# A change to a kernel

A Trainium2 kernel in raw Bass. Each change is traced through the code before it is run; then its result is given, and at the end why.

## The inputs

From the reference program:

~~~python
kernel_name = 'mk_xattn_ffn_d1_seqx_r4_1bff6b'
~~~

The reference program's inputs, by name, type and shape:

~~~text
x: float32 [4, 512, 512]
ctx_2048: float32 [4, 512, 512]
L0_xattn_Wq: float32 [512, 512]
L0_xattn_Wk: float32 [512, 512]
L0_xattn_Wv: float32 [512, 512]
L0_ffn_Wr: float32 [512, 7]
L0_ffn_br: float32 [7]
L0_ffn_gate_bias: float32 [7]
L0_ffn_Wup: float32 [7, 512, 512]
L0_ffn_bup: float32 [7, 512]
L0_ffn_Wgate: float32 [7, 512, 512]
L0_ffn_bgate: float32 [7, 512]
L0_ffn_Wdown: float32 [7, 512, 512]
L0_ffn_bdown: float32 [7, 512]
L0_ffn_Wsu: float32 [512, 512]
L0_ffn_bsu: float32 [512]
L0_ffn_Wsg: float32 [512, 512]
L0_ffn_bsg: float32 [512]
L0_ffn_Wsd: float32 [512, 512]
L0_ffn_bsd: float32 [512]
~~~

## The kernel

This version passes the check below. Parts that the changes do not touch are left out, as marked.

~~~python
from contextlib import ExitStack
import concourse.bass as bass
from concourse import mybir
FP32 = mybir.dt.float32
FP32R = mybir.dt.float32r
ALU = mybir.AluOpType
ACT = mybir.ActivationFunctionType
AX = mybir.AxisListType
P = 128
def moe_layer(nc, x, x_t, ctx_t, wq_t, wk_t, wv_t, w_all, b_up_gate, b_down, w_router, b_router, gate_bias, xn_dram,
              out):
    TOKENS, D = x.shape
    BATCH = ctx_t.shape[0]
    SEQ = TOKENS // BATCH
    CTX = ctx_t.shape[3]
    DC = D // P
    HD = 16
    TILES = TOKENS // P
    BT = SEQ // P
    MT = CTX // P
    GROUPS = D // P
    HEADS = D // HD
    QUADS = 4
    UNITS = BATCH * GROUPS
# ... lines 25 to 27 left out
    EARLY = 2
    WIDE = xn_dram.shape[1]
    with ExitStack() as ctx:
        att = ExitStack()
        def sem(name):
            return ctx.enter_context(nc.semaphore(name))
        def sb(name, shape, dt=FP32):
            return ctx.enter_context(nc.sbuf_tensor(name, shape, dt))
        def asb(name, shape, dt=FP32):
            return att.enter_context(nc.sbuf_tensor(name, shape, dt))
        def ps(name, shape):
            return att.enter_context(nc.psum_tensor(name, shape, FP32))
# ... lines 40 to 43 left out
        x_sb = sb("x_sb", [P, TILES, D])
        ident = sb("ident", [P, P])
        raw_loaded = [sem(f"raw_loaded{m}") for m in range(3)]
# ... lines 47 to 54 left out
        wq_hi, wq_lo = (asb(n, [P, GROUPS, DC, P], FP32R) for n in ("wq_hi", "wq_lo"))
        wk_hi, wk_lo = (asb(n, [P, GROUPS, DC, P], FP32R) for n in ("wk_hi", "wk_lo"))
        wv_hi, wv_lo = (asb(n, [P, DC, D], FP32R) for n in ("wv_hi", "wv_lo"))
        ctx_hi, ctx_lo = (asb(n, [P, DC, CTX], FP32R) for n in ("ctx_hi", "ctx_lo"))
        mv = asb("mv", [P, BT, 2])
        with ExitStack() as shared:
            q_raw, k_raw = (shared.enter_context(nc.sbuf_tensor(n, [P, EARLY, DC, P], FP32)) for n in ("q_raw", "k_raw"))
            v_raw = shared.enter_context(nc.sbuf_tensor("v_raw", [P, DC, D], FP32))
        probs = asb("probs", [P, 2, QUADS, SEQ])
        with ExitStack() as shared:
            q_raw2, k_raw2 = (shared.enter_context(nc.sbuf_tensor(n, [P, GROUPS - EARLY, DC, P], FP32))
                              for n in ("q_raw2", "k_raw2"))
# ... lines 67 to 71 left out
        eps = asb("eps", [P, SEQ])
# ... lines 73 to 79 left out
        wmean = o_sb[:].rearrange("p (g n) -> p g n", n=P)
        lower, sign = asb("lower", [P, 1]), asb("sign", [P, 1])
        scores = ps("scores", [P, QUADS, SEQ])
        o_ps = ps("o_ps", [P, SEQ])
        bank_a, bank_b = ps("bank_a", [P, 512]), ps("bank_b", [P, 512])
        tr = ps("tr", [P, 512])
# ... lines 86 to 93 stand in the diff
        w_high, w_split = sem("w_high"), sem("w_split")
        n2_ready, n2_stored = sem("n2_ready"), [sem("n2_stored0"), sem("n2_stored1")]
        ident_zero, ident_set, blocks_set, masks_set = (
            sem(n) for n in ("ident_zero", "ident_set", "blocks_set", "masks_set"))
        ones_set, zeros_set, y_filled = sem("ones_set"), sem("zeros_set"), sem("y_filled")
        power_set, mean_ready, rsqrt_ready = sem("power_set"), sem("mean_ready"), sem("rsqrt_ready")
        var_known = sem("var_known")
        xt_high, xt_split = sem("xt_high"), sem("xt_split")
        first_v, v_ready = sem("first_v"), sem("v_ready")
        a_ready, a_free = sem("a_ready"), sem("a_free")
        b_ready, b_free = sem("b_ready"), sem("b_free")
        tr_ready, tr_free = sem("tr_ready"), sem("tr_free")
        sqq_done, sqk_done = sem("sqq_done"), sem("sqk_done")
        ssq_ready, ssk_ready = sem("ssq_ready"), sem("ssk_ready")
        rq_ready, rk_ready = sem("rq_ready"), sem("rk_ready")
        r2q_ready, r2k_ready = sem("r2q_ready"), sem("r2k_ready")
        norm_done, q_stacked, k_stacked = sem("norm_done"), sem("q_stacked"), sem("k_stacked")
        sc_ready, p_ready, pv_done, o_evac = (sem(n) for n in ("sc_ready", "p_ready", "pv_done", "o_evac"))
        dve_step, act_step = sem("dve_step"), sem("act_step")
        passed = sem("passed")
        block = att.enter_context(nc.Block())
        def bcast(v, n):
            return v.rearrange("(a n) -> a n", a=1).to_broadcast([P, n])
        W_AT = {w: n for n, w in enumerate(("k0", "q0", "v", "k1", "q1", "q2", "k2", "q3", "k3"))}
        def batch_of(u):
            b, g = divmod(u, GROUPS)
# ... lines 120 to 126 stand in the diff
                if bank == "a":
                    order += [("v", b + 1, 2 * g - 3)] * (more and g >= 2)
                    order += [("k", u + 2)] * ahead
                elif bank == "b":
                    order += [("v", b + 1, 2 * g - 4)] * (more and g >= 2) + [("q", u + 2)] * ahead
                else:
                    order += [("l", b - 1, 2)] * (behind and g == 3) + [("eps", b + 1)] * (more and g == 2)
                    order += [("out", u - 1, 1)] * (u > 0)
                    order += [("sum_k", u + 1)] * (u + 1 < UNITS)
# ... lines 136 to 138 left out
                    order += [("gates", b - 1, 0)] * (behind and g == 2) + [("sum_q", u + 2)] * ahead
            if bank == "tr":
                order.append(("out", UNITS - 1, 1))
            return {use: n for n, use in enumerate(order)}
        A_AT, B_AT, TR_AT = uses("a"), uses("b"), uses("tr")
# ... lines 144 to 148 left out
        def _(pool):
            nc.gpsimd.memset(ident[:], 0.0).then_inc(ident_zero, 1)
            nc.gpsimd.memset(power[:], -0.5).then_inc(power_set, 1)
            pool.wait_ge(ident_zero, 1)
            nc.gpsimd.affine_select(out=ident[:], in_=ident[:], compare_op=ALU.not_equal, fill=1.0, base=0,
# ... lines 154 to 158 left out
            nc.gpsimd.memset(share, 1.0 / D).then_inc(share_set, 1)
# ... lines 160 to 177 left out
            def norm2(b, i):
                if i == 0:
                    pool.wait_ge(rsqrt_ready, b + 1)
                    pool.wait_ge(xt_split, BT)
                if b or i >= 2:
                    pool.wait_ge(n2_stored[i % 2], 16 * (2 * b + i // 2))
# ... lines 184 to 199 stand in the diff
                    root2_q(u + 1)
                    root2_k(u + 1)
                if behind and g == 1:
                    root(b - 1, 1)
                    norm2(b - 1, 0)
# ... lines 205 to 210 left out
                    nc.gpsimd.memset(v_sb[1][:, :, :, HD:], 1.0).then_inc(ones_set, 1)
        @block.sync
        def _(sp):
            x_v = x.rearrange("(t p) d -> p t d", p=P)
            def load_context(b):
# ... lines 216 to 228 stand in the diff
            sp.dma_start(q_raw2[:], wq_t[:, EARLY:]).then_inc(w_loaded["q2"], 16)
            sp.dma_start(k_raw2[:], wk_t[:, EARLY:]).then_inc(w_loaded["k2"], 16)
            sp.dma_start(wr[:], w_router).then_inc(r_loaded, 16)
            sp.dma_start(brt[:], bcast(b_router, ER)).then_inc(r_loaded, 16)
            sp.dma_start(gbt[:], bcast(gate_bias, ER)).then_inc(r_loaded, 16)
            sp.dma_start(x_sb[:, BT:, :], x_v[:, BT:, :]).then_inc(x_rest, 16)
# ... lines 235 to 240 left out
            zeros = xt2[:, 1].rearrange("p c n -> p (c n)").unsqueeze(1)
            for rows, width in ((xn_dram, D), (out, D), (xn_dram[:, D:], WIDE - D)):
                spare = rows[TOKENS:, 0:width].rearrange("(s p) d -> p s d", p=P)
                sp.dma_start(spare, zeros[:, :, 0:width].to_broadcast([P, 2, width])).then_inc(y_filled, 16)
# ... lines 245 to 272 left out
        def _(pe):
            used = {"a": 0, "b": 0, "tr": 0}
            def begin(bank, at, use, free):
                assert at[use] == used[bank], (bank, use)
                used[bank] += 1
                if at[use]:
                    pe.wait_ge(free, at[use])
            def scored(u, s):
# ... lines 281 to 286 left out
                else:
                    pe.wait_ge(v_ready, MT - 1)
                    pe.wait_ge(wmean_read, 1)
                for part in (k_hi, k_lo):
                    for j in range(QUADS):
                        rows = slice(32 * j, 32 * j + 32)
                        last = nc.tensor.matmul(scores[:, j, :], part[rows, u % 2, ab, mt * P:(mt + 1) * P],
                                                q_st[rows, u % 2, ab, :], start=(part is k_hi), stop=(part is k_lo),
                                                skip_group_check=True)
                last.then_inc(sc_ready, 1)
            def weighed(t):
                u, s = divmod(t, STEPS)
                b, g = divmod(u, GROUPS)
# ... lines 300 to 305 left out
                for j in range(QUADS):
                    head = g * (P // HD) + 2 * j + ab
                    last = nc.tensor.matmul(o_ps[32 * j:32 * j + HD + 1, :], v_sb[b % 2][:, mt, head, :],
                                            probs[:, t % 2, j, :], start=(mt == 0), stop=(mt == MT - 1),
                                            skip_group_check=True)
                last.then_inc(pv_done, 1)
            def three(at, stat, mov, first, last):
                for a, b in ((0, 0), (0, 1), (1, 0)):
                    ins = nc.tensor.matmul(at, stat[a], mov[b], start=(first and a + b == 0), stop=(last and a == 1),
                                           skip_group_check=True)
                return ins
            TURNS = [(c, a, b) for c in range(DC) for a, b in ((0, 0), (0, 1), (1, 0))]
            def q_turns(u, first, end):
                g = u % GROUPS
# ... lines 320 to 322 left out
                for c, a, b in TURNS[first:end]:
                    if g == 0 and a + b == 0:
                        pe.wait_ge(xt_split, u // GROUPS * DC + c + 1)
                    last = nc.tensor.matmul(bank_b[:], (wq_hi, wq_lo)[a][:, g, c, :], (xt_hi, xt_lo)[b][:, c, :],
                                            start=(c == 0 and a + b == 0), stop=(c == DC - 1 and a == 1),
                                            skip_group_check=True)
                if end == len(TURNS):
                    last.then_inc(b_ready, 1)
            def k_turns(u, first, end):
                g = u % GROUPS
                if first == 0:
                    begin("a", A_AT, ("k", u), a_free)
                    pe.wait_ge(w_split, W_AT[f"k{g}"] + 1)
                    if u:
                        pe.wait_ge(ctx_split, (u // GROUPS + 1) * MT)
                for c, a, b in TURNS[first:end]:
                    if u == 0 and a + b == 0:
                        pe.wait_ge(ctx_split, c + 1)
                    last = nc.tensor.matmul(bank_a[:], (wk_hi, wk_lo)[a][:, g, c, :], (ctx_hi, ctx_lo)[b][:, c, :],
                                            start=(c == 0 and a + b == 0), stop=(c == DC - 1 and a == 1),
                                            skip_group_check=True)
                if end == len(TURNS):
                    last.then_inc(a_ready, 1)
            def v_all(at, b, mt):
                pe.wait_ge(w_split, W_AT["v"] + 1)
                pe.wait_ge(ctx_split, b * MT + mt + 1 if b else MT)
                keys = slice(mt * P, (mt + 1) * P)
                for c in range(DC):
                    last = three(at, (ctx_hi[:, c, keys], ctx_lo[:, c, keys]), (wv_hi[:, c, :], wv_lo[:, c, :]),
                                 c == 0, c == DC - 1)
                return last
            def sum_q(u):
                begin("tr", TR_AT, ("sum_q", u), tr_free)
                pe.wait_ge(sqq_done, u + 1)
                nc.tensor.matmul(tr[:], blocks[:], sq[:], start=True, stop=True).then_inc(tr_ready, 1)
            def sum_k(u):
                begin("tr", TR_AT, ("sum_k", u), tr_free)
                pe.wait_ge(sqk_done, u + 1)
                nc.tensor.matmul(tr[:], blocks[:], sq[:], start=True, stop=True).then_inc(tr_ready, 1)
            def out_transposes(u, ab):
                begin("tr", TR_AT, ("out", u, ab), tr_free)
                pe.wait_ge(o_evac, 2 * u + ab + 1)
                for t in range(BT):
                    last = nc.tensor.transpose(tr[:, t * P:(t + 1) * P], o_sb[:, t * P:(t + 1) * P], ident[:])
                last.then_inc(tr_ready, 1)
            def four_transposes(at, src):
                for c in range(DC):
                    last = nc.tensor.transpose(at[:, c * P:(c + 1) * P], src[:, c * P:(c + 1) * P], ident[:])
                return last
            def eps_rows(b):
                begin("tr", TR_AT, ("eps", b), tr_free)
                pe.wait_ge(var_known, b + 1)
                for t in range(BT):
                    last = nc.tensor.matmul(tr[:, t * P:(t + 1) * P], mv[:, t, 1:2].to_broadcast([P, P]), ident[:],
                                            start=True, stop=True, skip_group_check=True)
                last.then_inc(tr_ready, 1)
            def weight_means(groups):
                for g in groups:
                    raw = q_raw[:, g] if g < EARLY else q_raw2[:, g - EARLY]
                    for c in range(DC):
                        last = nc.tensor.matmul(scores[:, 2, g * P:(g + 1) * P], share, raw[:, c, :], start=(c == 0),
                                                stop=(c == DC - 1), skip_group_check=True)
                last.then_inc(wmean_ready, 1)
            def norm2_transposes(b, i):
                begin("tr", TR_AT, ("l", b, i), tr_free)
                pe.wait_ge(n2_ready, tile_of(b, i) + 1)
                four_transposes(tr, xn[:, 2 + i % 2, :]).then_inc(tr_ready, 1)
            def gates(b, i):
                begin("tr", TR_AT, ("gates", b, i), tr_free)
                pe.wait_ge(tr_free, TR_AT["l", b, i + 1] + 1)
                for t in range(2):
                    for c in range(DC):
                        last = nc.tensor.matmul(tr[:, t * ER:(t + 1) * ER], xt2[:, t, c, :], wr[:, c, :],
                                                start=(c == 0), stop=(c == DC - 1), skip_group_check=True)
                last.then_inc(tr_ready, 1)
            def between(u, s):
                b, g, more, behind = batch_of(u)
                ahead = u + 2 < UNITS
                if u == 0 and s == 0:
                    q_turns(1, 0, 12)
                    k_turns(1, 0, K_TURNS[s][1])
                    sum_q(1)
                elif s in (0, 1) and u + 1 < UNITS:
                    k_turns(u + 1, *K_TURNS[s])
                if s == 0:
                    if behind and g == 3:
                        norm2_transposes(b - 1, 2)
                    if more and g == 2:
                        eps_rows(b + 1)
                elif s == 1 and u:
                    out_transposes(u - 1, 1)
                elif s == 2:
# ... lines 415 to 418 left out
                    if u + 1 < UNITS:
                        sum_k(u + 1)
# ... lines 421 to 441 left out
                elif s == 7 and ahead:
                    k_turns(u + 2, *K_TURNS[s])
                    sum_q(u + 2)
            def after(u, s):
                b, g, more, behind = batch_of(u)
                if s == 6 and more and g >= 1:
# ... lines 448 to 455 stand in the diff
            weight_means((0,))
# ... lines 457 to 469 stand in the diff
            for u in range(UNITS):
                for s in range(STEPS):
                    scored(u, s)
                    between(u, s)
                    if u or s:
# ... lines 475 to 480 left out
        def _(act):
            def high(name, dst, src, g):
                act.wait_ge(w_loaded[name], 16)
                nc.scalar.activation(dst, src, ACT.Copy).then_inc(w_high, 1)
            def x_high(b, c):
                if b:
                    act.wait_ge(xt_loaded[c % 2], 16 * (2 * b - 1 + c // 2))
                    if c == 0:
                        act.wait_ge(b_ready, B_AT["q", b * GROUPS - 1] + 1)
                else:
                    act.wait_ge(xt_first[c // 2], 16)
                nc.scalar.activation(xt_hi[:, c, :], xn[:, c % 2 if b else c, :], ACT.Copy).then_inc(xt_high, 1)
            def square_q(u):
                act.wait_ge(b_ready, B_AT["q", u] + 1)
                act.wait_ge(tr_ready, TR_AT["sum_k", max(u - 1, 0)] + 1 if u != 1 else TR_AT["sum_q", 0] + 1)
                nc.scalar.activation(sq[:], bank_b[:], ACT.Square).then_inc(sqq_done, 1)
            def square_k(u):
                act.wait_ge(a_ready, A_AT["k", u] + 1)
                if u:
                    act.wait_ge(tr_ready, TR_AT["sum_q", u] + 1)
# ... lines 501 to 518 left out
                nc.scalar.activation(r0[:], r0[:], ACT.Exp, scale=-0.5).then_inc(rq_ready, 1)
            def root_k(u):
                logged()
                nc.scalar.activation(r0[:], r0[:], ACT.Exp, scale=-0.5).then_inc(rk_ready, 1)
            def group_out(u, ab):
                n = 2 * u + ab
# ... lines 525 to 530 stand in the diff
                nxt = u + 1 < UNITS
                if s == 0:
                    if u and nxt:
                        log_q(u + 1)
                elif s == 1:
# ... lines 536 to 542 left out
                elif s == 2:
                    if nxt:
                        square_k(u + 1)
                    if more and g == 2:
                        for mt in (2, 3):
                            keys = slice(mt * P, (mt + 1) * P)
                            nc.scalar.activation(ctx_hi[:, :, keys], ctx_raw[:, :, keys], ACT.Copy).then_inc(ctx_high, 1)
# ... lines 550 to 563 left out
            def first_v_out(n, mt):
                act.wait_ge(first_v, n)
                nc.scalar.copy(v_sb[0][:, mt, :, 0:HD], scores[:, mt, :].rearrange("p (h d) -> p h d", d=HD))\
                  .then_inc(v_ready, 1)
            nc.scalar.preload_act_table_set("natural_log_exp_and_others")
            high("k0", wk_hi[:, 0], k_raw[:, 0], 0)
# ... lines 570 to 595 stand in the diff
                for s in range(STEPS):
                    t = STEPS * u + s
                    before_exp(u, s)
                    act.wait_ge(sc_ready, t + 1)
                    if t > 1:
# ... lines 601 to 603 left out
                    nc.scalar.activation(probs[:, t % 2], scores[:], ACT.Exp).then_inc(p_ready, 1)
            group_out(UNITS - 1, 1)
        @block.vector
        def _(dve):
# ... lines 608 to 610 left out
            def done(ins):
                steps[0] += 1
                ins.then_inc(dve_step, 1)
                dve.wait_ge(dve_step, steps[0])
# ... lines 615 to 618 left out
            def stat(tile, to):
                done(nc.vector.bn_stats(stats[:], x_sb[:, tile, :]))
                done(nc.vector.bn_aggr(to, stats[:]))
            def ask_roots(of, half):
                nc.vector.tensor_scalar(mean_sq[:, half], of[:, :, 1], LN_EPS, None, ALU.add).then_inc(mean_ready, 1)
            def ask_eps():
                dve.sem_inc(var_known)
            def weight_low(name, lo, raw, hi, wait=True):
                assert W_AT[name] == split_count[0] - (split_count[0] > 2)
                split_count[0] += 1
# ... lines 629 to 638 stand in the diff
            def context_low(mt):
                keys = slice(mt * P, (mt + 1) * P)
                nc.vector.tensor_tensor(ctx_lo[:, :, keys], ctx_raw[:, :, keys], ctx_hi[:, :, keys].bitcast(FP32),
                                        ALU.subtract).then_inc(ctx_split, 1)
            def context_split(b, mt):
                if mt == 0:
                    dve.wait_ge(ctx_loaded, 16 * (b + 1))
                    dve.wait_ge(a_ready, A_AT["k", b * GROUPS - 1] + 1)
                keys = slice(mt * P, (mt + 1) * P)
# ... lines 648 to 652 left out
            def x_low(b, c, high):
                raw = xn[:, c % 2 if b else c, :]
                dve.wait_ge(xt_high, high)
                nc.vector.tensor_tensor(xt_lo[:, c, :], raw, xt_hi[:, c, :].bitcast(FP32), ALU.subtract)\
                  .then_inc(xt_split, 1)
            def x_split(b, c):
                dve.wait_ge(xt_loaded[c % 2], 16 * (2 * b - 1 + c // 2))
                raw = xn[:, c % 2, :]
                done(nc.vector.tensor_copy(xt_hi[:, c, :], raw))
                nc.vector.tensor_tensor(xt_lo[:, c, :], raw, xt_hi[:, c, :].bitcast(FP32), ALU.subtract)\
                  .then_inc(xt_split, 1)
            def eps_out(b):
                take_tr(("eps", b))
                done(nc.vector.tensor_scalar(eps[:], tr[:], HD * RMS_EPS, HD * RMS_EPS * LN_EPS, ALU.mult, ALU.add))
                dve.sem_inc(tr_free)
            def norm2_out(b, i):
# ... lines 669 to 671 left out
                nc.vector.tensor_copy(xt2[:, i % 2], tr[:].rearrange("p (c n) -> p c n", c=DC)).then_inc(tr_free, 1)
            def gates_out(b, i):
                take_tr(("gates", b, i))
                t = tile_of(b, i)
                nc.vector.tensor_tensor(gate[:, t:t + 2, :], tr[:, 0:2 * ER].rearrange("p (t e) -> p t e", e=ER),
                                        brt[:].unsqueeze(1).to_broadcast([P, 2, ER]), ALU.add).then_inc(tr_free, 1)
            def v_out(b, mt):
# ... lines 679 to 685 left out
                dve.sem_inc(free)
                dve.sem_inc(v_ready)
            def sums_q(u):
                take_tr(("sum_q", u))
                done(nc.vector.tensor_tensor(ssq[:], tr[:], eps[:], ALU.add))
                dve.sem_inc(tr_free)
                dve.sem_inc(ssq_ready)
            def sums_k(u):
                take_tr(("sum_k", u))
                done(nc.vector.tensor_scalar(ssk[:], tr[:], HD * RMS_EPS, None, ALU.add))
                dve.sem_inc(tr_free)
                dve.sem_inc(ssk_ready)
# ... lines 698 to 706 left out
            def newton_q(u):
                dve.wait_ge(r2q_ready, u + 1)
                dve.wait_ge(b_free, B_AT["q", u] + 1)
                newton(qn, ssq)
                dve.wait_ge(norm_done, 2 * u + 1 if u else 2)
# ... lines 712 to 716 left out
            def twin_read(then):
                if stacked:
                    dve.wait_ge(stacked[-1], stacked.count(stacked[-1]))
                stacked.append(then)
            def stack_q(u, ab):
                twin_read(q_stacked)
                done(nc.vector.stream_shuffle(twin[:], qn[:], (UPPER_TWICE, LOWER_TWICE)[ab]))
                at = q_st[:, u % 2, ab, :]
                done(nc.vector.tensor_copy(at, twin[:]))
                nc.vector.scalar_tensor_tensor(at, twin[:], lower[:, 0:1], at.bitcast(FP32),
                                               ALU.mult, ALU.subtract).then_inc(q_stacked, 1)
            def stack_k(u, ab):
                twin_read(k_stacked)
                done(nc.vector.stream_shuffle(twin[:], kn[:], (UPPER_TWICE, LOWER_TWICE)[ab]))
                hi = k_hi[:, u % 2, ab, :]
                done(nc.vector.tensor_scalar(hi, twin[:], sign[:, 0:1], None, ALU.mult))
                nc.vector.scalar_tensor_tensor(k_lo[:, u % 2, ab, :], twin[:], sign[:, 0:1], hi.bitcast(FP32),
                                               ALU.mult, ALU.subtract).then_inc(k_stacked, 1)
            def finalize(u, ab):
                b, g = divmod(u, GROUPS)
                take_tr(("out", u, ab))
                o_t = tr[:].rearrange("p (t j d) -> p t j d", t=BT, d=32)
                done(nc.vector.reciprocal(rec[:], o_t[:, :, :, HD]))
                done(nc.vector.tensor_tensor(o_n[:], o_t[:, :, :, 0:HD],
                                             rec[:].unsqueeze(3).to_broadcast([P, BT, QUADS, HD]), ALU.mult))
                dve.sem_inc(tr_free)
                xs = x_sb[:, b * BT:(b + 1) * BT, g * P:(g + 1) * P]\
                    .rearrange("p t (j h d) -> p t j h d", h=2, d=HD)[:, :, :, ab, :]
                done(nc.vector.tensor_tensor(xs, xs, o_n[:], ALU.add))
            def step(u, s):
                b, g, more, behind = batch_of(u)
                nxt = u + 1 < UNITS
                coming = 1 if u == 0 else b + 2 if g == GROUPS - 1 else BATCH
                def stat1(i):
                    if coming < BATCH:
                        if u == 0 and i == 0:
                            dve.wait_ge(x_rest, 16)
                        stat(tile_of(coming, i), mv[:, i, :])
                if s == 0:
                    if more and g == 2:
                        eps_out(b + 1)
                    if u:
                        stack_q(u, 1)
                    else:
                        sums_q(1)
                elif s == 1:
                    if behind and g == 3:
                        norm2_out(b - 1, 2)
                    if more and g == 2:
                        context_split(b + 1, 0)
                    if nxt:
                        first_root_q(u + 1)
# ... lines 769 to 774 stand in the diff
                        context_split(b + 1, 1)
                    if u == 0:
                        v_out(0, 2)
                    if more and g >= 2:
                        v_out(b + 1, 2 * g - 4)
# ... lines 780 to 783 left out
                    if more and g == 2:
                        x_low(b + 1, 3, DC + 2 * (b + 1))
                    stat1(0)
                    stat1(1)
                    if behind and g == 1:
                        stat(tile_of(b - 1, 2), mv2[:, 2, :])
# ... lines 790 to 795 stand in the diff
                    if behind and g == 0:
                        stat(tile_of(b - 1, 0), mv2[:, 0, :])
                    if behind and g == 1:
                        stat(tile_of(b - 1, 3), mv2[:, 3, :])
                        ask_roots(mv2, 1)
                elif s == 4:
# ... lines 802 to 805 left out
                    if nxt:
                        first_root_k(u + 1)
                        stack_q(u + 1, 0)
                    if u < 2:
                        weight_split(f"k{u + EARLY}", wk_hi[:, u + EARLY], wk_lo[:, u + EARLY], k_raw2[:, u])
# ... lines 811 to 820 left out
                elif s == 6:
                    if more and g == 1:
                        x_low(b + 1, 0, DC + 2 * b + 1)
                        x_split(b + 1, 1)
                    if nxt:
                        stack_k(u + 1, 0)
                    stat1(3)
                    if coming < BATCH:
                        ask_eps()
                    if behind and g == 0:
                        stat(tile_of(b - 1, 1), mv2[:, 1, :])
                else:
# ... lines 833 to 836 left out
                    if nxt:
                        stack_k(u + 1, 1)
                    if more and g == 1:
                        x_split(b + 1, 2)
            def context_low_chunk(c):
                dve.wait_ge(ctx_high, c + 1)
                nc.vector.tensor_tensor(ctx_lo[:, c, :], ctx_raw[:, c, :], ctx_hi[:, c, :].bitcast(FP32), ALU.subtract)\
                  .then_inc(ctx_split, 1)
            nc.vector.memset(o_ps[:], 0.0).then_inc(masks_set, 1)
            dve.wait_ge(blocks_set, 3)
# ... lines 847 to 872 stand in the diff
                low = nc.vector.tensor_tensor(wv_lo[:, two, :], v_raw[:, two, :], wv_hi[:, two, :].bitcast(FP32),
# ... lines 874 to 888 stand in the diff
                for s in range(STEPS):
                    step(u, s)
            finalize(UNITS - 1, 1)
        att.close()
        TS = 2 * P
# ... lines 894 to 914 left out
        before = sb("before", [P, P])
# ... lines 916 to 930 left out
        def two_banks(name):
            return ctx.enter_context(nc.psum_tensor(name, [P, 2, 2, TS], FP32))
        xt_ps, u_ps, z_ps, y_ps = two_banks("xt_ps"), two_banks("u_ps"), two_banks("z_ps"), two_banks("y_ps")
        y_v = y_ps[:].rearrange("p j a n -> p j (a n)")
        b_loaded = [sem("b_loaded0"), sem("b_loaded1")]
        var_ready, rstd_ready, gates_read = sem("var_ready"), sem("rstd_ready"), sem("gates_read")
        t2_ready, t2_done, gate_part, sel_ready, exp_ready = (
            sem(n) for n in ("t2_ready", "t2_done", "gate_part", "sel_ready", "exp_ready"))
        iota_set, before_set, picked_ready, window_ready, window_read = (
            sem(n) for n in ("iota_set", "before_set", "picked_ready", "window_ready", "window_read"))
        start_ready, hots_ready, table_ready, index_ready = (
            sem(n) for n in ("start_ready", "hots_ready", "table_ready", "index_ready"))
        xg_first = sem("xg_first")
        xg_loaded, xt_ready, xh_done, xl_done = (sem(n) for n in ("xg_loaded", "xt_ready", "xh_done", "xl_done"))
        u_ready, uh_done, ul_done, z_ready, s_done = (
            sem(n) for n in ("u_ready", "uh_done", "ul_done", "z_ready", "s_done"))
        g_done, gh_done, gl_done, y_ready, y_done = (
            sem(n) for n in ("g_done", "gh_done", "gl_done", "y_ready", "y_done"))
        y_scaled, y_stored, hi_done, lo_done = (sem(n) for n in ("y_scaled", "y_stored", "hi_done", "lo_done"))
        row_saved, row_moved, dense_ready, dense_stored, target_ready = (
            sem(n) for n in ("row_saved", "row_moved", "dense_ready", "dense_stored", "target_ready"))
        added, out_stored, dve2 = sem("added"), sem("out_stored"), sem("dve2")
        block2 = ctx.enter_context(nc.Block())
        def routed(engine, head, tile, first_tile=None):
# ... lines 955 to 973 left out
        def _(sp):
# ... lines 975 to 978 left out
            def load_biases(j, par):
                sp.dma_start(b_ug[:, par], b_up_gate[bass.ds(j, 1)].rearrange("a p m c -> p (a m) c"))\
                  .then_inc(b_loaded[par], 16)
                sp.dma_start(bd[:, par, :], b_down[bass.ds(j, 1), :].to_broadcast([P, D])).then_inc(b_loaded[par], 16)
# ... lines 983 to 992 left out
            for t in range(2 * NA):
                sp.wait_ge(added, t + 1)
                sp.dma_start(out.rearrange("(t p) d -> p t d", p=P)[:, t, :], x_sb[:, t, :]).then_inc(out_stored, 16)
# ... lines 996 to 1014 left out
            sp.sem_inc(passed)
        @block2.gpsimd
        def _(pool):
# ... lines 1018 to 1022 left out
            def gather(n):
# ... lines 1024 to 1031 left out
                pool.sem_inc(passed)
# ... lines 1033 to 1037 left out
            def scatter(n):
                nc.gpsimd.tensor_copy(target[:], table[:, bass.ds((n - NA + 1) * 2, 2)]).then_inc(target_ready, 1)
                pool.wait_ge(target_ready, n - NA + 2)
                pool.sem_inc(passed)
                for h in range(2):
                    pool.wait_ge(y_scaled, (n - NA + 1) * 2 + (h + 1))
                    pool.sem_inc(passed)
# ... lines 1045 to 1049 left out
                pool.sem_inc(passed)
# ... lines 1051 to 1071 left out
        def _(pe):
            def norm_transposes(t):
# ... lines 1074 to 1078 left out
                bank = xt_ps[:, t % 2].rearrange("p a n -> p (a n)")
                for c in range(DC):
                    last = nc.tensor.transpose(bank[:, c * P:(c + 1) * P], y_sb[:, t % 2, c * P:(c + 1) * P], ident[:])
# ... lines 1082 to 1089 left out
            def three(out_ps, stat, mov, first, last):
                for a, b in ((0, 0), (0, 1), (1, 0)):
                    ins = nc.tensor.matmul(out_ps, stat[a], mov[b], start=(first and a + b == 0),
                                           stop=(last and a == 1), skip_group_check=True)
                return ins
            def x_transposes(n):
# ... lines 1096 to 1099 left out
                for b in range(2):
                    for a in range(2):
                        c = 2 * b + a
                        for h in range(2):
                            last = nc.tensor.transpose(xt_ps[:, b, a, h * P:(h + 1) * P],
                                                       xg[:, h, c * P:(c + 1) * P], ident[:])
                    last.then_inc(xt_ready, 1)
            def prefixes(n):
# ... lines 1108 to 1111 left out
                nc.tensor.matmul(at, before[:], picked[:], start=True, stop=False, skip_group_check=True)
                for t in range(TILES):
                    behind = [P, TILES - t, ER]
                    last = nc.tensor.matmul(at[:, t + 1:, :], ones[:], picked[:, t:t + 1, :].to_broadcast(behind),
                                            start=False, stop=(t == TILES - 1), skip_group_check=True)
# ... lines 1117 to 1125 left out
            def tile(n, par, j=0, ahead=None, behind_up=None, windows=0):
# ... lines 1127 to 1131 left out
                for b in range(2):
# ... lines 1133 to 1136 left out
                    for c in range(DC):
                        for a in range(2):
                            cols = slice((2 * b + a) * P, (2 * b + a + 1) * P)
# ... lines 1140 to 1147 left out
                for b in range(2):
# ... lines 1149 to 1152 left out
                    for c in range(DC):
                        if b == 0:
                            pe.wait_ge(ul_done, n * 4 + (c + 1))
                        for a in range(2):
                            cols = slice((2 * b + a) * P, (2 * b + a + 1) * P)
# ... lines 1158 to 1166 left out
                for c in range(DC):
                    pe.wait_ge(gl_done, n * 4 + (c + 1))
                    for h in range(2):
                        rows = slice(h * P, (h + 1) * P)
# ... lines 1171 to 1174 left out
            def idle_products(count):
                for _ in range(count):
                    nc.tensor.matmul(y_v[:, 0, 0:P], ident[:], ident[:], start=True, stop=True, skip_group_check=True)
# ... lines 1178 to 1195 left out
            def head(j, par, nth, first):
                pe.wait_ge(lo_done, j * 6 + 6)
                pe.sem_inc(passed)
            routed(pe, head, tile)
        @block2.scalar
        def _(act):
            def split(j, par, m, halves=(0, 1)):
                act.wait_ge(raw_loaded[m], j * 16 + 16)
                for h in halves:
                    two = slice(2 * h, 2 * h + 2)
                    nc.scalar.activation(w_sb[:, par, 0, m, two], w_raw[:, m, two], ACT.Copy).then_inc(hi_done, 1)
            def x_high(n):
                for b in range(2):
                    act.wait_ge(xt_ready, n * 2 + (b + 1))
                    nc.scalar.activation(x_hi[:, 2 * b:2 * b + 2, :], xt_ps[:, b], ACT.Copy).then_inc(xh_done, 1)
# ... lines 1211 to 1263 left out
        def _(dve):
            steps = [0]
            def done(ins):
                steps[0] += 1
                ins.then_inc(dve2, 1)
                dve.wait_ge(dve2, steps[0])
            def split(j, par, m, halves=(0, 1)):
                for h in halves:
                    two = slice(2 * h, 2 * h + 2)
                    dve.wait_ge(hi_done, j * 6 + (2 * m + h + 1))
                    nc.vector.tensor_tensor(w_sb[:, par, 1, m, two], w_raw[:, m, two],
                                            w_sb[:, par, 0, m, two].bitcast(FP32), ALU.subtract).then_inc(lo_done, 1)
            def splits(j, par, ms):
                return lambda: [split(j, par, m) for m in ms]
            def x_low(n):
                for b in range(2):
                    dve.wait_ge(xh_done, n * 2 + (b + 1))
                    two = slice(2 * b, 2 * b + 2)
                    nc.vector.tensor_tensor(x_lo[:, two, :], xt_ps[:, b], x_hi[:, two, :].bitcast(FP32), ALU.subtract)\
                      .then_inc(xl_done, 1)
            last_batch = TILES - BT
            for t in range(BT):
                done(nc.vector.bn_stats(stats[:], x_sb[:, last_batch + t, :]))
# ... lines 1287 to 1289 left out
            x_low(0)
            dve.wait_ge(rstd_ready, 1)
            def norm(t):
                nc.vector.tensor_scalar(y_sb[:, t % 2, :], x_sb[:, last_batch + t, :], mv2[:, t, 0:1],
                                        rsqrt[:, 0, t:t + 1], ALU.subtract, ALU.mult).then_inc(n2_ready, 1)
# ... lines 1295 to 1297 left out
            def last_gates():
# ... lines 1299 to 1310 left out
                nc.vector.tensor_tensor(gate[:, last_batch:, :], gates, brt[:].unsqueeze(1)
                                        .to_broadcast([P, BT, ER]), ALU.add).then_inc(gates_read, 1)
            def begin_choice():
# ... lines 1314 to 1322 left out
                done(nc.vector.tensor_tensor(biased[:], gate[:], gbt[:].unsqueeze(1).to_broadcast(whole), ALU.add))
            def choose(k):
                done(nc.vector.tensor_reduce(top[:], biased[:], axis=AX.X, op=ALU.max))
                done(nc.vector.tensor_tensor(key[:], biased[:], top[:].unsqueeze(2).to_broadcast(whole), ALU.is_equal))
                done(nc.vector.tensor_tensor(key[:], key[:], order[:].unsqueeze(1).to_broadcast(whole), ALU.mult))
                done(nc.vector.tensor_reduce(top[:], key[:], axis=AX.X, op=ALU.max))
                done(nc.vector.tensor_tensor(hot[:, k], key[:], top[:].unsqueeze(2).to_broadcast(whole), ALU.is_equal))
# ... lines 1330 to 1334 left out
            def chosen():
                nc.vector.tensor_tensor(picked[:, 0:TILES, :], hot[:, 0], hot[:, 1], ALU.add).then_inc(picked_ready, 1)
                done(nc.vector.tensor_tensor(top[:], prob[:, 0, :], prob[:, 1, :], ALU.max))
                nc.vector.tensor_tensor(prob[:], prob[:], top[:].unsqueeze(1).to_broadcast(both), ALU.subtract)\
                  .then_inc(sel_ready, 1)
            def probabilities():
# ... lines 1341 to 1343 left out
                done(nc.vector.tensor_tensor(prob[:], prob[:], top[:].unsqueeze(1).to_broadcast(both), ALU.mult))
# ... lines 1345 to 1400 left out
            def tile(n, par, j=0, x_tile=None, during_u=None, before_x=None, during_z=None, during_y=None):
# ... lines 1402 to 1418 left out
                for c in range(DC):
# ... lines 1420 to 1426 left out
                    nc.vector.tensor_tensor(g_lo[:, c, :], g_sb[:, c, :], g_hi[:, c, :].bitcast(FP32),
                                            ALU.subtract).then_inc(gl_done, 1)
                if during_y:
                    during_y()
                if x_tile is None:
                    dve.wait_ge(y_stored, (n - NA + 1) * 32)
                    dve.sem_inc(passed)
# ... lines 1434 to 1444 left out
                if x_tile is None or n == NA - 1:
# ... lines 1446 to 1451 left out
                    if x_tile is not None:
                        dve.sem_inc(y_scaled)
                        dve.sem_inc(y_scaled)
                    dve.wait_ge(row_moved, n - NA + 2)
                    dve.sem_inc(passed)
# ... lines 1457 to 1471 left out
            def head(j, par, nth, first):
                dve.wait_ge(b_loaded[par], nth * 32 + 32)
                dve.sem_inc(passed)
# ... lines 1475 to 1524 left out
~~~

## The check

Each version is built for the chip and then run in the instruction-level simulator with its race detector on. The run must end, and the outputs must be finite and agree with the reference within bounds. A version can fail by a data race, a semaphore race, a deadlock, NaN or inf, wrong values, a read of memory that it has not written, or a refusal by the build. The simulator fills memory that was never written with NaN and refuses most reads of bytes that still belong to an earlier tile.

## Change 1, to the kernel above

~~~diff
--- before.py
+++ after.py
@@ -86,8 +86,8 @@
         x_first = [sem(f"x_first{t}") for t in range(2)]
         xt_first = [sem(f"xt_first{t}") for t in range(2)]
         xt_loaded = [sem(f"xt_loaded{t}") for t in range(2)]
-        share_set, wmean_ready, wmean_read, q0_centred, q_centred = (
-            sem(n) for n in ("share_set", "wmean_ready", "wmean_read", "q0_centred", "q_centred"))
+        share_set, wmean_ready, wmean_read, q_centred = (
+            sem(n) for n in ("share_set", "wmean_ready", "wmean_read", "q_centred"))
         x_rest, r_loaded = sem("x_rest"), sem("r_loaded")
         w_loaded = {n: sem(f"w_loaded_{n}") for n in ("k0", "q0", "v", "k1", "q1", "k2", "q2")}
         ctx_loaded, ctx_high, ctx_split = sem("ctx_loaded"), sem("ctx_high"), sem("ctx_split")
@@ -120,7 +120,7 @@
             return b, g, b + 1 < BATCH, b >= 1
         def uses(bank):
             order = {"a": [("k", 0), ("k", 1)], "b": [("q", 0), ("q", 1), ("v", 0, 2)],
-                     "tr": [("sum_k", 0), ("eps", 0), ("sum_q", 0), ("sum_q", 1)]}[bank]
+                     "tr": [("eps", 0), ("sum_k", 0), ("sum_q", 0), ("sum_q", 1)]}[bank]
             for u in range(UNITS):
                 b, g, more, behind = batch_of(u)
                 ahead = u + 2 < UNITS
@@ -184,16 +184,9 @@
                     pool.wait_ge(tr_ready, TR_AT["l", b if i >= 2 else b - 1, (i + 2) % 4] + 1)
                 nc.gpsimd.tensor_scalar(xn[:, 2 + i % 2, :], x_sb[:, tile_of(b, i), :], mv2[:, i, 0:1],
                                         rsqrt[:, 1, i:i + 1], ALU.subtract, ALU.mult).then_inc(n2_ready, 1)
-            def centre(g, raw):
-                nc.gpsimd.tensor_tensor(raw, raw, wmean[:, g, :].unsqueeze(1).to_broadcast([P, DC, P]), ALU.subtract)\
-                  .then_inc(q_centred, 1)
             nc.gpsimd.memset(xt2[:, 1], 0.0).then_inc(zeros_set, 1)
             root2_k(0)
             root2_q(0)
-            pool.wait_ge(wmean_read, 1)
-            centre(1, q_raw[:, 1])
-            for g in range(EARLY, GROUPS):
-                centre(g, q_raw2[:, g - EARLY])
             for u in range(UNITS):
                 b, g, more, behind = batch_of(u)
                 if u + 1 < UNITS:
@@ -216,13 +209,13 @@
                 sp.dma_start(ctx_raw[:], ctx_t[b]).then_inc(ctx_loaded, 16)
             def load_x(b, c):
                 sp.dma_start(xn[:, c % 2, :], x_t[b, :, c]).then_inc(xt_loaded[c % 2], 16)
+            for h in range(2):
+                sp.dma_start(x_sb[:, 2 * h:2 * h + 2, :], x_v[:, 2 * h:2 * h + 2, :]).then_inc(x_first[h], 16)
             sp.dma_start(k_raw[:, 0], wk_t[:, 0]).then_inc(w_loaded["k0"], 16)
             load_context(0)
             sp.dma_start(q_raw[:, 0], wq_t[:, 0]).then_inc(w_loaded["q0"], 16)
             for h in range(2):
                 sp.dma_start(xn[:, 2 * h:2 * h + 2, :], x_t[0, :, 2 * h:2 * h + 2]).then_inc(xt_first[h], 16)
-            for h in range(2):
-                sp.dma_start(x_sb[:, 2 * h:2 * h + 2, :], x_v[:, 2 * h:2 * h + 2, :]).then_inc(x_first[h], 16)
             sp.dma_start(v_raw[:], wv_t).then_inc(w_loaded["v"], 16)
             sp.dma_start(q_raw[:, 1], wq_t[:, 1]).then_inc(w_loaded["q1"], 16)
             sp.dma_start(k_raw[:, 1], wk_t[:, 1]).then_inc(w_loaded["k1"], 16)
@@ -448,8 +441,12 @@
                     k_turns(u + 2, *K_TURNS[s])
             pe.wait_ge(ident_set, 1)
             pe.wait_ge(blocks_set, 3)
-            for _ in range(14):
-                nc.tensor.matmul(tr[:, 0:P], ident[:], ident[:], start=True, stop=True, skip_group_check=True)
+            def unread(count):
+                for _ in range(count):
+                    nc.tensor.matmul(scores[:, 3, 0:P], ident[:], ident[:], start=True, stop=True, skip_group_check=True)
+            unread(20)
+            eps_rows(0)
+            unread(8)
             k_turns(0, 0, 6)
             pe.wait_ge(share_set, 1)
             pe.wait_ge(w_loaded["q0"], 16)
@@ -457,13 +454,12 @@
             k_turns(0, 6, 12)
             sum_k(0)
             q_turns(0, 0, 12)
-            eps_rows(0)
+            sum_q(0)
             v_all(scores[:, 0, :], 0, 0).then_inc(first_v, 1)
-            sum_q(0)
             v_all(scores[:, 1, :], 0, 1).then_inc(first_v, 1)
             pe.wait_ge(w_loaded["q1"], 16)
             pe.wait_ge(w_loaded["q2"], 16)
-            pe.wait_ge(q0_centred, 1)
+            pe.wait_ge(q_centred, 1)
             weight_means((1, 2, 3))
             v_all(scores[:, 3, :], 0, 3).then_inc(first_v, 1)
             pe.wait_ge(r_loaded, 48)
@@ -525,6 +521,8 @@
                 act.wait_ge(pv_done, (n + 1) * MT)
                 if n:
                     act.wait_ge(tr_ready, TR_AT["out", (n - 1) // 2, (n - 1) % 2] + 1)
+                else:
+                    act.wait_ge(q_centred, GROUPS)
                 nc.scalar.copy(o_sb[:], o_ps[:]).then_inc(o_evac, 1)
             def before_exp(u, s):
                 b, g, more, behind = batch_of(u)
@@ -570,26 +568,25 @@
             act.wait_ge(ctx_loaded, 16)
             for c in range(DC):
                 nc.scalar.activation(ctx_hi[:, c, :], ctx_raw[:, c, :], ACT.Copy).then_inc(ctx_high, 1)
-            act.wait_ge(q0_centred, 1)
+            act.wait_ge(q_centred, 1)
             high("q0", wq_hi[:, 0], q_raw[:, 0], 0)
             square_k(0)
             for c in range(DC):
                 x_high(0, c)
             log_k(0)
             root_k(0)
+            act.wait_ge(w_loaded["v"], 16)
+            nc.scalar.activation(wv_hi[:, 0:2, :], v_raw[:, 0:2, :], ACT.Copy).then_inc(w_high, 1)
             square_q(0)
-            act.wait_ge(w_loaded["v"], 16)
-            for h in range(2):
-                two = slice(2 * h, 2 * h + 2)
-                nc.scalar.activation(wv_hi[:, two, :], v_raw[:, two, :], ACT.Copy).then_inc(w_high, 1)
-            first_v_out(1, 0)
+            nc.scalar.activation(wv_hi[:, 2:4, :], v_raw[:, 2:4, :], ACT.Copy).then_inc(w_high, 1)
             log_q(0)
             root_q(0)
+            first_v_out(1, 0)
+            high("k1", wk_hi[:, 1], k_raw[:, 1], 1)
             first_v_out(2, 1)
             act.wait_ge(wmean_ready, 2)
-            nc.scalar.copy(wmean[:, 1:], scores[:, 2, P:].rearrange("p (g n) -> p g n", n=P)).then_inc(wmean_read, 1)
-            high("k1", wk_hi[:, 1], k_raw[:, 1], 1)
-            act.wait_ge(q_centred, 1)
+            act.wait_ge(q_centred, 2)
+            nc.scalar.copy(wmean[:, 2:], scores[:, 2, 2 * P:].rearrange("p (g n) -> p g n", n=P)).then_inc(wmean_read, 1)
             high("q1", wq_hi[:, 1], q_raw[:, 1], 1)
             first_v_out(3, 3)
             for u in range(UNITS):
@@ -629,10 +626,14 @@
                 if wait:
                     dve.wait_ge(w_high, split_count[0])
                 nc.vector.tensor_tensor(lo, raw, hi.bitcast(FP32), ALU.subtract).then_inc(w_split, 1)
+            def centre_later(g):
+                raw = q_raw2[:, g - EARLY]
+                dve.wait_ge(wmean_read, 1)
+                done(nc.vector.tensor_tensor(raw, raw, wmean[:, g, :].unsqueeze(1).to_broadcast([P, DC, P]),
+                                             ALU.subtract))
+                dve.sem_inc(q_centred)
             def weight_split(name, hi, lo, raw):
-                if name[0] == "q":
-                    dve.wait_ge(q_centred, int(name[1]))
-                else:
+                if name[0] == "k":
                     dve.wait_ge(w_loaded["k2"], 16)
                 done(nc.vector.tensor_copy(hi, raw))
                 weight_low(name, lo, raw, hi, wait=False)
@@ -769,6 +770,8 @@
                     if u:
                         finalize(u - 1, 1)
                 elif s == 2:
+                    if u == 0:
+                        centre_later(2)
                     if u < 2:
                         weight_split(f"q{u + EARLY}", wq_hi[:, u + EARLY], wq_lo[:, u + EARLY], q_raw2[:, u])
                     if more and g == 2:
@@ -790,6 +793,8 @@
                 elif s == 3:
                     if nxt:
                         newton_q(u + 1)
+                    if u == 0:
+                        centre_later(3)
                     if more and g == 2:
                         context_split(b + 1, 3)
                     stat1(2)
@@ -847,26 +852,28 @@
             done(nc.vector.tensor_reduce(lower[:], blocks[:].rearrange("p (j n) -> p j n", n=32)[:, :, HD],
                                          axis=AX.X, op=ALU.add))
             done(nc.vector.tensor_scalar(sign[:], lower[:], 2.0, -1.0, ALU.mult, ALU.add))
+            def centre(g):
+                dve.wait_ge(wmean_ready, g + 1)
+                nc.vector.tensor_tensor(q_raw[:, g], q_raw[:, g],
+                                        scores[:, 2, g * P:(g + 1) * P].unsqueeze(1).to_broadcast([P, DC, P]),
+                                        ALU.subtract).then_inc(q_centred, 1)
+            for h in range(2):
+                dve.wait_ge(x_first[h], 16)
+                for t in (2 * h, 2 * h + 1):
+                    stat(t, mv[:, t, :])
+            ask_eps()
             weight_low("k0", wk_lo[:, 0], k_raw[:, 0], wk_hi[:, 0])
+            eps_out(0)
             for c in range(DC):
                 context_low_chunk(c)
-            dve.wait_ge(wmean_ready, 1)
-            nc.vector.tensor_tensor(q_raw[:, 0], q_raw[:, 0],
-                                    scores[:, 2, 0:P].unsqueeze(1).to_broadcast([P, DC, P]), ALU.subtract)\
-              .then_inc(q0_centred, 1)
+            centre(0)
             weight_low("q0", wq_lo[:, 0], q_raw[:, 0], wq_hi[:, 0])
             x_low(0, 0, 1)
+            x_low(0, 1, 2)
             sums_k(0)
-            for c in range(1, DC):
-                x_low(0, c, c + 1)
-            dve.wait_ge(x_first[0], 16)
-            stat(0, mv[:, 0, :])
-            stat(1, mv[:, 1, :])
+            x_low(0, 2, 3)
+            x_low(0, 3, 4)
             first_root_k(0)
-            dve.wait_ge(x_first[1], 16)
-            stat(2, mv[:, 2, :])
-            stat(3, mv[:, 3, :])
-            ask_eps()
             for h in range(2):
                 two = slice(2 * h, 2 * h + 2)
                 dve.wait_ge(w_high, 2 + h + 1)
@@ -874,15 +881,15 @@
                                               ALU.subtract)
             low.then_inc(w_split, 1)
             split_count[0] += 2
-            eps_out(0)
             newton_k(0)
             sums_q(0)
             stack_k(0, 0)
             first_root_q(0)
+            weight_low("k1", wk_lo[:, 1], k_raw[:, 1], wk_hi[:, 1])
+            newton_q(0)
+            centre(1)
+            stack_q(0, 0)
             stack_k(0, 1)
-            newton_q(0)
-            stack_q(0, 0)
-            weight_low("k1", wk_lo[:, 1], k_raw[:, 1], wk_hi[:, 1])
             weight_low("q1", wq_lo[:, 1], q_raw[:, 1], wq_hi[:, 1])
             stack_q(0, 1)
             for u in range(UNITS):
~~~

### Trace

1. The hunks in order.
- Semaphore `q0_centred` goes and `q_centred` stays.
- The `tr` order becomes eps 0, sum_k 0, sum_q 0, sum_q 1.
- GpSimd loses `centre` and its `wmean_read` wait.
- The two `x_first` DMAs move to the front of the SP queue.
- PE: the warm-up goes to `scores[:, 3, 0:P]`, `eps_rows(0)` moves forward, `sum_q(0)` comes before the first `v_all`, and the wait becomes `q_centred >= 1`.
- ACT: `group_out(0,0)` waits `q_centred >= 4`. The wv, square_q, log_q, k1 and wmean pieces are reordered, and only `wmean[:, 2:]` is copied.
- DVE: `centre_later` is called at u=0, s=2 and s=3. `weight_split` loses its q wait. In the prologue, stats and eps come first, `centre(0)` and `centre(1)` read PSUM, and `stack_q(0,0)` precedes `stack_k(0,1)`.

2. Do the `tr` turns agree with the code? PE calls `eps_rows(0)` with used=0, `sum_k(0)` with 1, `sum_q(0)` with 2 and `sum_q(1)` with 3. TR_AT gives 0, 1, 2, 3, so the assertion in `begin` holds. `eps_rows(0)` has no tr_free wait, and nothing earlier now writes `tr`. `sum_k(0)` waits tr_free 1 from `eps_out(0)`. `sum_q(0)` waits tr_free 2 from `sums_k(0)`. `square_q(0)` waits tr_ready `TR_AT["sum_k", 0] + 1` = 2, so `sq` has been read by sum_k before ACT rewrites it.

3. Could the start deadlock around eps? DVE waits x_first[0] and x_first[1] (SP has no waits ahead of them), runs four stats each closed by `done`, then `ask_eps()`. PE finishes 20 unread products, waits var_known 1 and writes `tr`. DVE needs w_high 1 for k0; ACT gives it after w_loaded k0. `eps_out(0)` then finds tr_ready 1. PE's `k_turns(0,0,6)` needs w_split 1 and ctx_split 2; DVE supplies w_split 1 before eps_out and ctx_split 2 after it. This link moves.

4. The rest of the prologue.
- PE `weight_means((0,))` gives wmean_ready 1. DVE `centre(0)` gives q_centred 1. ACT `high("q0")` gives w_high 2. DVE takes low q0.
- ACT `square_k(0)` needs a_ready from PE's turns 6 to 12, which need only ctx_split 4. Then come four x_high.
- DVE x_low 1 and 2, then `sums_k(0)`. This needs PE sum_k, which needs sqk_done 1, issued before the x_high. x_low 3 and 4 follow.
- ACT log_k waits for the k sums that DVE has posted. root_k is then free, and so is `first_root_k(0)`.
- ACT posts w_high 3, then square_q, which needs b_ready. PE q_turns needs xt_split 4, already on its way. Then w_high 4. DVE waits 3 and 4 in turn.
- PE sum_q runs before v_all, with tr_free 2 and sqq_done 1 both available. DVE `sums_q(0)` follows newton_k, and ACT log_q and root_q follow that.
- ACT `first_v_out(1,0)` needs first_v 1, and v_all needs w_split 3, posted before newton_k. ACT k1 gives w_high 5, which DVE takes.

No cycle appears. GpSimd has root2_k(0) then root2_q(0), the order in which DVE asks.

5. Weight counters. ACT posts k0=1, q0=2, v=3 and 4, k1=5, q1=6. DVE's split_count at k1 is 4, and 4-1=3 equals W_AT k1. At q1 it is 5, giving 4. At q2 it is 6, giving 5. The assertions hold, and the wait for q1 is w_high 6.

6. Is PSUM bank `scores[:, 2]` shared safely? (SEQ=512, one bank per quad.) PE writes groups 1 to 3 after q_centred 1, so centre(0)'s read is over. DVE `centre(1)` waits wmean_ready 2. ACT would be a second reader of the bank; the Trainium skill's PSUM page says two engines on one bank and quadrant collide, read against read included. ACT has `act.wait_ge(q_centred, 2)` before its copy, which closes it. PE meanwhile writes bank 3, and ACT `first_v_out(2,1)` reads bank 1. scored(0,0) overwrites bank 2 after v_ready 3 and wmean_read 1; wmean_read follows q_centred 2, so centre(1)'s read is covered too.

7. The unread products write bank 3 early. The only later user is `v_all(scores[:, 3, :], 0, 3)` on the same PE queue, starting with start=True. No printed line of another engine reads that bank before first_v 3.

8. Is `centre(1)` legal and ordered? One PSUM input and one SBUF input, fp32 out to SBUF. The PSUM page allows one tensor input from PSUM. The q_raw[:, 1] load is covered by PE's w_loaded q1 wait ahead of weight_means. The in-place write follows the PE reads through wmean_ready 2. ACT reads it after q_centred 2; DVE's own low q1 waits w_high 6, which follows that. Same-engine read-after-write on DVE needs a semaphore, and this chain is one.

9. Groups 2 and 3. `wmean[:, 2:]` is [P,2,128], matching `scores[:, 2, 2 * P:]`. centre_later(2) waits wmean_read 1, ends in `done`, and precedes weight_split q2 in the same step. centre_later(3) runs at s=3, and q3 is split at u=1, s=2. The q_raw2 load is covered by PE's w_loaded q2 wait, then wmean_ready 2, ACT and wmean_read. Dropping the wait in weight_split is therefore covered.

10. `wmean` is `o_sb`. Can group_out(0,0) overwrite it first? The q_centred posts are centre 0, centre 1, later 2, later 3, so 4 = GROUPS; the wait is met only after both reads finish. Can it hang? group_out(0,0) needs pv_done 4, so it belongs after the fourth exp; its exact step is left out. centre_later(3) sits behind newton_q(1), ahead of DVE's step 4. The roots for newton_q(1) come from early ACT steps, partly unseen. No printed line makes DVE steps 0 to 3 wait on group_out.

11. q_centred as a semaphore: every increment is on DVE in program order. PE's and ACT's `>= 1` waits come before increment 2 can occur, since that needs wmean_ready 2 from PE. Increment 3 follows wmean_read, hence ACT's `>= 2`.

12. The stack reorder. twin_read waits on the last stacker's semaphore at its count: k 1 before stack_q(0,0), q 1 before stack_k(0,1), k 2 before stack_q(0,1). `kn` must survive newton_q(0). Its call is `newton(qn, ssq)`; the body is left out, and the printed arguments do not name kn. qn is complete after the norm_done wait of 2.

13. Exp(0) writes `probs`, allocated after the released q_raw, k_raw and v_raw (4+4+8 KiB against 16 KiB), so low q1 must finish first. The guard is among left-out lines near `if t > 1`. Before the change, low k1 and q1 came after stack_q(0,0) and before stack_q(0,1). Now they come still no later than stack_q(0,1), and k1 earlier. Any wait on w_split or on q_stacked 2 keeps covering them.

14. `mv` and `eps`: mv is next written by stat1(0) at u=0, s=2, after eps_out(0), which follows PE's read. eps is complete through `done` before sums_q(0). var_known stays at one post per batch.

15. Weighing: no printed line yields a fault. The riskiest new access is the DVE read of scores bank 2 in centre(1) beside ACT's read of it, closed by `act.wait_ge(q_centred, 2)`. Next is wmean inside o_sb, closed by `act.wait_ge(q_centred, GROUPS)`. The residue is unseen: newton's scratch and the guard of exp(0). The forecast is a pass.

Verdict before the run: it passes the check (chance of passing: 86 in 100).

### Result

The version passed the check. It also gave the right result on a Trainium2 chip.

## Why change 1 passed

A near version failed with a data race:

~~~text
PsumBankConflict: PSUM bank conflict (core 0): Activation READ(scores) and the earlier DVE READ(scores) both use PSUM bank 2, partitions 0-31, and nothing orders them: the earlier instruction is DVE instruction #41 and engine Activation is only synchronized with DVE instructions through #30.
Prior Instruction I-4217 : DVE TensorTensor wait:S[wmean_ready]>=2 out=[dt.float32@q_raw_set+512:[[1024, 128], [1, 512]]] in=[dt.float32@q_raw_set+512:[[1024, 128], [1, 512]], dt.float32@scores_set+1152:[[2048, 128], [0, 4], [1, 128]]] op=AluOpType.subtract  update:S[q_centred]++1
[cut]
~~~

From that version to this one (the hunks that bear on the fault; 4 others are left out):

~~~diff
--- before.py
+++ after.py
@@ -584,6 +586,6 @@
             first_v_out(2, 1)
             act.wait_ge(wmean_ready, 2)
+            act.wait_ge(q_centred, 2)
             nc.scalar.copy(wmean[:, 2:], scores[:, 2, 2 * P:].rearrange("p (g n) -> p g n", n=P)).then_inc(wmean_read, 1)
-            act.wait_ge(q_centred, 2)
             high("q1", wq_hi[:, 1], q_raw[:, 1], 1)
             first_v_out(3, 3)
@@ -881,6 +888,6 @@
             weight_low("k1", wk_lo[:, 1], k_raw[:, 1], wk_hi[:, 1])
             newton_q(0)
+            centre(1)
             stack_q(0, 0)
-            centre(1)
             stack_k(0, 1)
             weight_low("q1", wq_lo[:, 1], q_raw[:, 1], wq_hi[:, 1])
~~~

The easiest break is a bank with two readers. `centre(1)` makes DVE read `scores[:, 2, P:2 * P]`, while ACT copies `scores[:, 2, 2 * P:]` into `wmean`. The columns are disjoint but the bank is the same.

Both reads follow PE through `wmean_ready` 2, and that orders neither against the other. ACT's `act.wait_ge(q_centred, 2)`, now ahead of the copy, does: `centre(1)` posts the second `q_centred` on completion.

In the near version that wait stood after the copy. Its message names DVE #41, I-4217, waiting `S[wmean_ready]>=2`, reading `scores_set+1152` (2 × 512 + 128) and updating `q_centred`: this is `centre(1)`. The Activation READ is likely the `wmean` copy, since ACT was synchronized with DVE only through #30. Moving `centre(1)` before `stack_q(0, 0)` brings the post earlier but does not by itself order ACT.

The deciding rule is in the PSUM page and the message: two engines on one bank and quadrant need an order, read against read included. The page reports such collisions on trn2. The near version on a chip: not run.

The second reuse, `wmean` inside `o_sb`, is held by `act.wait_ge(q_centred, GROUPS)`: centres 0 and 1 and the two `centre_later` calls post four.

The trace in hindsight. The forecast was right. Step 6 decided it: it named the ACT and DVE reads of bank 2 and the line that orders them, the same pair that the near version's message points to.

Step 7 is false in "The only later user is `v_all(scores[:, 3, :], 0, 3)`": `first_v_out(3, 3)` reads that bank, and `scored` writes `scores[:, j, :]` for j = 3 before ACT's Exp reads all of `scores`. Its conclusion stands, since these come later.

The result settles the doubts of steps 10, 12 and 13 for this version. They rested on left-out lines: where `group_out(0, 0)` stands, the body of `newton`, and the guard of the first Exp. Step 6 also took the `else` branch of `scored` with its condition unseen.

To carry over. When a change lets a second engine read PSUM directly, list every engine's reads of that bank and quadrant, disjoint columns included, and find a wait that orders the two readers themselves; a shared wait on the PE producer does not.
